# A change to a kernel

A Trainium2 kernel in raw Bass. Each change is traced through the code before it is run; then its result is given, and at the end why.

## The inputs

From the reference program:

~~~python
kernel_name = 'mk_perceiver_d1_seqx_r4_e643f4'
~~~

The reference program's inputs, by name, type and shape:

~~~text
x: float32 [32, 64, 256]
ctx_1024: float32 [32, 1601, 256]
_lenS2: int32 [32]
L0_xattn_Wk: float32 [256, 256]
L0_xattn_bk: float32 [256]
L0_xattn_Wq: float32 [256, 256]
L0_xattn_bq: float32 [256]
L0_xattn_Wv: float32 [256, 256]
L0_xattn_bv: float32 [256]
L0_attn_W_w: float32 [768, 256]
L0_attn_W_b: float32 [768]
L0_attn_proj_w: float32 [256, 256]
L0_attn_proj_b: float32 [256]
L0_attn_ln_g: float32 [256]
L0_attn_ln_b: float32 [256]
L0_attn_rpb: float32 [1023, 16]
L0_ffn_w_gate: float32 [768, 256]
L0_ffn_w_up: float32 [768, 256]
L0_ffn_w_down: float32 [256, 768]
~~~

## The kernel

This version passes the check below. Parts that the changes do not touch are left out, as marked.

~~~python
from contextlib import ExitStack
import numpy as np
import concourse.bass as bass
from concourse import mybir
ALU = mybir.AluOpType
ACT = mybir.ActivationFunctionType
AX = mybir.AxisListType
F32 = mybir.dt.float32
F16 = mybir.dt.float16
I32 = mybir.dt.int32
P = 128
B, SQ, D, H = 32, 64, 256, 16
DH = D // H
LK = 1601
KT = D // P
ROWS = B * SQ
TILES = ROWS // P
PAIRS = H // 2
NT = -(-LK // P)
LAST = LK - (NT - 1) * P
CH = 512
HALF = 2 * CH
NCH = -(-LK // CH)
W_SCALE = 256.0
MASK = 32768.0
ROW_M, ROW_MASK, KROWS = 96, 104, 105
LN_EPS = 1e-5
ROUND = 12582912.0
VW = DH + 1
def chunk(c):
    return c * CH, min((c + 1) * CH, LK)
C_ID, C_HM, C_EXT, C_DM, C_IQ = 0, 128, 130, 131, 139
C_ALL = C_IQ + SQ
def constants():
    c = np.zeros((P, C_ALL), np.float32)
    p = np.arange(P)
    c[:, C_ID:C_ID + P] = np.eye(P)
    for a in range(2):
        c[:, C_HM + a] = (p % 32) // DH == a
    c[ROW_MASK, C_EXT] = MASK
    for j in range(PAIRS):
        c[ROW_M + j, C_DM + j] = -1.0
# ... lines 43 to 61 stand in the diff
PER = {k: sum(x[0] == k for x in SCHEDULE) for k in ("Q", "K", "V", "MX", "MT", "OT", "ST", "PV", "CH")}
RING = 3
def inverse_deviation(dve, ve, sd, r, t, step, sqrt_ready, first):
    dve.wait_ge(sqrt_ready, 1)
    dve.reciprocal(r, sd).then_inc(step, 1)
    dve.wait_ge(step, first + 1)
    dve.tensor_tensor(t, r, r, ALU.mult).then_inc(step, 1)
    dve.wait_ge(step, first + 2)
    dve.tensor_tensor(t, t, ve, ALU.mult).then_inc(step, 1)
    dve.wait_ge(step, first + 3)
    dve.tensor_scalar(t, t, -0.5, 1.5, ALU.mult, ALU.add).then_inc(step, 1)
    dve.wait_ge(step, first + 4)
    dve.tensor_tensor(r, r, t, ALU.mult).then_inc(step, 1)
    dve.wait_ge(step, first + 5)
def cross_attention(nc, sb, ctx, dram):
    def alloc(name, shape, dt):
        return ctx.enter_context(nc.sbuf_tensor(name, shape, dt))
    def psum(name, shape):
        return ctx.enter_context(nc.psum_tensor(name, shape, F32))
# ... lines 81 to 94 stand in the diff
    WV_LO = alloc("WV_LO", [P, KT, D], F16)
    BQ = alloc("BQ", [P, PAIRS], F32)
    BK = alloc("BK", [P, KT], F32)
    BV = alloc("BV", [P, D], F32)
    LENI = alloc("LENI", [P, B], I32)
    LEN = alloc("LEN", [P, B], F32)
    LENP = alloc("LENP", [B, 1], F32)
    LENPI = alloc("LENPI", [B, 1], I32)
    CTX = alloc("CTX", [P, KT, LK], F32)
    CTX_HI = alloc("CTX_HI", [P, 2, KT, LK], F16)
    CTX_LO = alloc("CTX_LO", [P, 2, KT, LK], F16)
# ... lines 106 to 112 stand in the diff
    Q1 = alloc("Q1", [P, PAIRS, SQ], F32)
    Q2 = alloc("Q2", [P, PAIRS, SQ], F32)
    QU = alloc("QU", [P, PAIRS, SQ], F16)
    MXP = alloc("MXP", [P, PAIRS, NCH], F32)
    MCOL = alloc("MCOL", [P, P], F32)
    OSB = alloc("OSB", [P, 4, SQ], F32)
    RDEN = alloc("RDEN", [P, H], F32)
    OTMP = alloc("OTMP", [P, H, DH], F32)
# ... lines 121 to 134 stand in the diff
    v_ps, v_sb = sem("v_ps"), sem("v_sb")
    q_ps, q_step = sem("q_ps"), sem("q_step")
    mx_ps, mx_done, m_col, m_ps, m_rows = (sem(s) for s in ("mx_ps", "mx_done", "m_col", "m_ps", "m_rows"))
    s_ps, p_sb, pv_done, o_sb, o_ps, o_step = (sem(s) for s in ("s_ps", "p_sb", "pv_done", "o_sb", "o_ps", "o_step"))
    QSTEPS, OSTEPS = 7, 4
    A_DMAS, B_DMAS = 13, 12
    def need(eng, s, value):
        if isinstance(value, int) and value <= 0:
            return
        eng.wait_ge(s, value)
    def free_bank(eng, b, pos, skipped):
        n, p = b, pos
        while True:
            p -= RING
            if p < 0:
                n, p = n - 1, max(q for q in range(len(UNITS)) if q % RING == pos % RING)
                if isinstance(n, int) and n < -1:
# ... lines 152 to 156 left out
        if kind == "K":
            need(eng, k_hi, PER["K"] * m + i + 1)
            need(eng, k_32, PER["K"] * m + i + 1)
        elif kind == "V":
            need(eng, v_sb, PER["V"] * m + i + 1)
        elif kind == "Q":
            need(eng, q_step, QSTEPS * m + 1)
        elif kind == "MX":
            need(eng, mx_done, PER["MX"] * m + i + 1)
        elif kind == "MT":
            need(eng, m_rows, m + 1)
        elif kind == "OT":
            need(eng, o_step, OSTEPS * (n - 1) + 2)
    def skip_for(b):
        def skipped(kind, n):
            if isinstance(n, int):
                if kind == "OT":
                    return n < 1
                return n >= B - 1
            return False
        return skipped
    def items(b, attend, prepare, split):
        for kind, i in SCHEDULE:
            if kind in ("ST", "PV") and not attend:
                continue
            if kind in ("Q", "K", "V", "MX", "MT") and not prepare:
                continue
            if kind == "CH" and not split:
                continue
            if kind == "OT" and isinstance(b, int) and b < 1:
                continue
            yield kind, i, (UNITS.index((kind, i)) if (kind, i) in UNITS else None)
    def run(eng, body):
        body(-1, 1, False, True, False)
        body(0, 0, True, True, True)
        body(0, 1, True, True, True)
        with eng.Fori(1, B // 2 - 1) as g:
            body(g, 0, True, True, True)
            body(g, 1, True, True, True)
        body(B // 2 - 1, 0, True, True, False)
        body(B // 2 - 1, 1, True, False, False)
# ... lines 198 to 223 stand in the diff
        def stack(n, u, half):
            lo, hi = (0, HALF) if half == 0 else (HALF, LK)
            s = stk_a if half == 0 else stk_b
            if half == 0:
                sp.wait_ge(mask_out, 16)
                need(sp, s_ps, NT * (n - 1))
            need(sp, k_lo, PER["K"] * n + 4 * (half + 1))
            if half == 0:
                sp.dma_start(STK[u][ROW_MASK:ROW_MASK + 1, :, :],
                             dram["kmask"][bass.ds(n, 1), :].rearrange("a (o t) -> a o t", o=1).broadcast_to([1, PAIRS, LK]))\
                    .then_inc(s, 16)
            for c in range(4):
                rows = slice(32 * c, 32 * c + 32)
# ... lines 237 to 244 stand in the diff
                load(b + 2)
            if prepare:
                stack(b + 1, 1 - u, 0)
                stack(b + 1, 1 - u, 1)
# ... lines 249 to 257 stand in the diff
            pool.wait_ge(k_32, PER["K"] * n + i + 1)
            if i < 4:
                need(pool, stk_a, 16 * A_DMAS * n)
            else:
                need(pool, stk_b, 16 * B_DMAS * n)
            pool.tensor_tensor(K_LO[:, i % 2, lo:hi], K32[:, i % 2, 0:hi - lo], K_HI[:, i % 2, lo:hi],
                               ALU.subtract).then_inc(k_lo, 1)
        def ctx_low(n, u, half):
            lo, hi = (0, HALF) if half == 0 else (HALF, LK)
# ... lines 267 to 272 stand in the diff
        ctx_low(1, 1, 1)
        def body(g, u, attend, prepare, split):
            b = 2 * g + u
            for kind, i, _ in items(b, attend, prepare, split):
                if kind == "K":
                    k_low(b + 1, i)
                elif kind == "CH":
                    ctx_low(b + 2, u, i)
        run(pool, body)
    @block.tensor
    def _(pe):
        pe.wait_ge(in_cst, 16)
# ... lines 285 to 300 stand in the diff
            skipped = skip_for(b)
            for kind, i, pos in items(b, attend, prepare, split):
                if pos is not None:
                    if kind == "OT":
                        pe.wait_ge(in_cst, 16)
                    free_bank(pe, b, pos, skipped)
                    bank = W_PS[pos % RING]
                if kind == "ST":
                    par = (u + i) % 2
                    if i == 0:
                        pe.wait_ge(m_rows, b + 1)
                    need(pe, p_sb, NT * b + i - 1)
                    m = P if i < NT - 1 else LAST
                    for j in range(PAIRS):
                        last = pe.matmul(S_PS[par][0:m, j * 2 * SQ:(j + 1) * 2 * SQ],
                                         STK[u][0:KROWS, j, i * P:i * P + m], QS[0:KROWS, u, j, :, :],
                                         start=True, stop=True)
                    last.then_inc(s_ps, 1)
                elif kind == "PV":
# ... lines 320 to 324 left out
                    for h in range(H):
                        r = 32 * (h % 4)
                        last = pe.matmul(O_PS[r:r + VW, (h // 4) * SQ:(h // 4 + 1) * SQ],
                                         V[u][0:m, i, h, :], PR[0:m, par, h * SQ:(h + 1) * SQ],
                                         start=(i == 0 and h < 4), stop=(i == NT - 1), skip_group_check=True)
                    last.then_inc(pv_done, 1)
                elif kind == "K":
                    c, m = i // 2, i % 2
                    lo, hi = chunk(c)
                    pe.wait_ge(ctx_lo, 2 * n + (1 if c < 2 else 2))
                    parts = [(WK_HI, CTX_HI), (WK_HI, CTX_LO), (WK_LO, CTX_HI)]
                    for e, (a, c_) in enumerate([(x, k) for x in parts for k in range(KT)]):
                        last = pe.matmul(bank[:, 0:hi - lo], a[0][:, c_, m * P:(m + 1) * P], a[1][:, w, c_, lo:hi],
                                         start=(e == 0), stop=(e == 5))
                    last.then_inc(k_ps, 1)
                elif kind == "V":
                    for s in range(2 if i < 6 else 1):
                        t = 2 * i + s
                        lo, hi = t * P, min((t + 1) * P, LK)
                        parts = [(CTX_HI, WV_HI), (CTX_HI, WV_LO), (CTX_LO, WV_HI)]
                        for e, (a, k) in enumerate([(x, k) for k in range(KT) for x in parts]):
                            last = pe.matmul(bank[0:hi - lo, s * D:(s + 1) * D], a[0][:, w, k, lo:hi], a[1][:, k, :],
                                             start=(e == 0), stop=(e == 5), skip_group_check=True)
# ... lines 348 to 356 stand in the diff
                    if i == 0:
                        pe.wait_ge(stk_a, 16 * A_DMAS * (n + 1))
                        pe.wait_ge(q_step, QSTEPS * (n + 1))
                    if i == 16:
                        pe.wait_ge(stk_b, 16 * B_DMAS * (n + 1))
                    if i < 24:
                        lo, hi = chunk(i // 8)
                        todo = [(i % 8, 0)]
                    else:
                        lo, hi = chunk(3)
                        todo = [((i - 24) * 4 + s, s) for s in range(4)]
                    for j, s in todo:
                        last = pe.matmul(bank[:, s * LAST:s * LAST + hi - lo], QS[0:KROWS, w, j, :, :],
                                         STK[w][0:KROWS, j, lo:hi], start=True, stop=True, skip_group_check=True)
                    last.then_inc(mx_ps, 1)
                elif kind == "MT":
                    pe.wait_ge(m_col, n + 1)
                    pe.transpose(bank[:, 0:P], MCOL[:, :], CST[:, C_ID:C_ID + P]).then_inc(m_ps, 1)
                elif kind == "OT":
                    pe.wait_ge(o_sb, b)
                    for g in range(4):
                        last = pe.transpose(bank[0:SQ, g * P:(g + 1) * P], OSB[:, g, :], CST[:, C_ID:C_ID + P])
                    last.then_inc(o_ps, 1)
        run(pe, body)
        pe.wait_ge(o_sb, B)
        pe.wait_ge(o_step, OSTEPS * (B - 2) + 2)
        for g in range(4):
            last = pe.transpose(W_PS[0][0:SQ, g * P:(g + 1) * P], OSB[:, g, :], CST[:, C_ID:C_ID + P])
        last.then_inc(o_ps, 1)
    @block.scalar
# ... lines 387 to 394 stand in the diff
            nc.scalar.activation(OSB[:, :, :], O_PS[:, 0:4 * SQ].rearrange("p (g q) -> p g q", g=4), ACT.Copy)\
                .then_inc(o_sb, 1)
        def body(g, u, attend, prepare, split):
            b = 2 * g + u
            n, w = b + 1, 1 - u
            for kind, i, pos in items(b, attend, prepare, split):
                bank = W_PS[pos % RING] if pos is not None else None
                if kind == "ST":
                    par = (u + i) % 2
                    m = P if i < NT - 1 else LAST
                    act.wait_ge(s_ps, NT * b + i + 1)
                    need(act, pv_done, NT * b + i - 1)
                    nc.scalar.activation(PR[0:m, par, :], S_PS[par][0:m, :], ACT.Exp).then_inc(p_sb, 1)
                elif kind == "K":
                    lo, hi = chunk(i // 2)
                    act.wait_ge(k_ps, PER["K"] * n + i + 1)
                    if i < 4:
# ... lines 412 to 419 stand in the diff
                    act.wait_ge(v_ps, PER["V"] * n + i + 1)
                    need(act, pv_done, NT * (n - 1))
                    t0, t1, m = (2 * i, 2 * i + 2, P) if i < 6 else (12, 13, LAST)
                    nc.scalar.activation(V[w][0:m, t0:t1, :, 0:DH],
                                         bank[0:m, 0:(t1 - t0) * D].rearrange("p (t h d) -> p t h d", t=t1 - t0, h=H),
                                         ACT.Copy, scale=1 / W_SCALE).then_inc(v_sb, 1)
            if attend:
                o_copy(b)
# ... lines 428 to 446 stand in the diff
        dve.wait_ge(ln_stat, TILES)
        for t in range(TILES):
# ... lines 449 to 462 stand in the diff
            need(dve, v_ps, PER["V"] * (n - 1))
            dve.tensor_copy(CTX_HI[:, u, :, lo:hi], CTX[:, :, lo:hi]).then_inc(ctx_hi, 1)
        ctx_high(0, 0, 0)
        ctx_high(0, 0, 1)
# ... lines 467 to 480 stand in the diff
            q = QSTEPS * n
# ... lines 482 to 488 stand in the diff
            dve.scalar_tensor_tensor(Q2[:, :, :], iq, LEN[:, col], Q1[:, :, :], ALU.is_lt, ALU.mult).then_inc(q_step, 1)
            dve.wait_ge(q_step, q + 2)
            dve.tensor_copy(QU[0:96], Q2[0:96]).then_inc(q_step, 1)
            dve.wait_ge(q_step, q + 3)
            dve.tensor_tensor(QU[64:96], Q2[64:96], QU[64:96], ALU.subtract).then_inc(q_step, 1)
            dve.wait_ge(q_step, q + 4)
            need(dve, s_ps, NT * (n - 1))
            for a in range(2):
                dve.tensor_scalar(QS[0:96, w, :, a, :], QU[0:96], CST[0:96, C_HM + a:C_HM + a + 1], None,
                                  ALU.mult).then_inc(q_step, 1)
            ie = CST[ROW_M:P, C_IQ:C_IQ + SQ].unsqueeze(1).broadcast_to([32, H, SQ])
            dve.tensor_scalar(QS[ROW_M:P, w, :, :, :].rearrange("p j a q -> p (j a) q"), ie, LEN[ROW_M:P, col],
                              CST[ROW_M:P, C_EXT:C_EXT + 1], ALU.is_lt, ALU.mult).then_inc(q_step, 1)
        def part_max(n, i, bank):
            dve.wait_ge(mx_ps, PER["MX"] * n + i + 1)
            if i == 0:
                need(dve, m_col, n)
            if i < 24:
                dve.tensor_reduce(MXP[:, i % 8, i // 8:i // 8 + 1], bank[:, :], AX.X, ALU.max).then_inc(mx_done, 1)
            else:
                g = 4 * (i - 24)
                dve.tensor_reduce(MXP[:, g:g + 4, 3], bank[:, 0:4 * LAST].rearrange("p (j t) -> p j t", j=4),
                                  AX.X, ALU.max).then_inc(mx_done, 1)
            if i == PER["MX"] - 1:
                dve.wait_ge(mx_done, PER["MX"] * (n + 1))
                need(dve, m_ps, n)
                dve.tensor_reduce(MCOL[:, ROW_M:ROW_M + PAIRS], MXP[:, :, :], AX.X, ALU.max).then_inc(m_col, 1)
        def max_rows(n, w, bank):
            dve.wait_ge(m_ps, n + 1)
            rows = slice(ROW_M, ROW_M + PAIRS)
            dve.tensor_tensor(QS[rows, w].rearrange("p j a q -> p j (a q)"),
                              bank[rows, 0:P].unsqueeze(1).broadcast_to([PAIRS, PAIRS, P]),
                              CST[rows, C_DM:C_DM + PAIRS].unsqueeze(2).broadcast_to([PAIRS, PAIRS, P]),
                              ALU.mult).then_inc(m_rows, 1)
        def out_rows(b, u, tile, bank):
            o = OSTEPS * b
            rows = slice(64 * u, 64 * u + 64)
            dve.wait_ge(o_ps, b + 1)
            if not isinstance(b, int) or b > 0:
                dve.wait_ge(o_step, o)
            heads = bank[0:SQ, :].rearrange("p (h d) -> p h d", h=H)
            dve.reciprocal(RDEN[rows, :], heads[:, :, DH]).then_inc(o_step, 1)
            dve.wait_ge(o_step, o + 1)
            dve.tensor_tensor(OTMP[rows], heads[:, :, 0:DH], RDEN[rows, :].unsqueeze(2).broadcast_to([SQ, H, DH]),
                              ALU.mult).then_inc(o_step, 1)
            dve.wait_ge(o_step, o + 2)
            o2 = OTMP[rows].rearrange("p h d -> p (h d)")
            dve.tensor_tensor(o2, o2, BV[rows, :], ALU.add).then_inc(o_step, 1)
            dve.wait_ge(o_step, o + 3)
# ... lines 538 to 544 stand in the diff
            for kind, i, pos in items(b, attend, prepare, split):
                bank = W_PS[pos % RING] if pos is not None else None
                if kind == "K":
                    lo, hi = chunk(i // 2)
                    dve.wait_ge(k_hi, PER["K"] * n + i + 1)
                    need(dve, k_lo, PER["K"] * n + i - 1)
                    dve.tensor_scalar(K32[:, i % 2, 0:hi - lo], bank[:, 0:hi - lo], 1 / W_SCALE, BK[:, i % 2:i % 2 + 1],
                                      ALU.mult, ALU.add).then_inc(k_32, 1)
                elif kind == "Q":
                    query_rows(n, w, bank, bass.ds(n, 1))
                elif kind == "MX":
                    part_max(n, i, bank)
                elif kind == "MT":
                    max_rows(n, w, bank)
                elif kind == "OT":
                    out_rows(b - 1, 1 - u, g - 1 + u, bank)
                elif kind == "CH":
                    ctx_high(b + 2, u, i)
        run(dve, body)
        out_rows(B - 1, 1, TILES - 1, W_PS[0])
def layer_norm(dve, x, y, stat, mv, ve, sd, r, t, step, root_ready, base=0):
    for i in range(TILES):
        dve.bn_stats(stat[:, i, :], x[:, i, :]).then_inc(step, 1)
    dve.wait_ge(step, base + TILES)
    for i in range(TILES):
        dve.bn_aggr(mv[:, i, :], stat[:, i, :]).then_inc(step, 1)
    dve.wait_ge(step, base + 2 * TILES)
    dve.tensor_scalar(ve, mv[:, :, 1], LN_EPS, None, ALU.add).then_inc(step, 1)
    inverse_deviation(dve, ve, sd, r, t, step, root_ready, base + 2 * TILES + 1)
    for i in range(TILES):
        dve.tensor_scalar(y[:, i, :], x[:, i, :], mv[:, i, 0:1], r[:, i:i + 1], ALU.subtract, ALU.mult).then_inc(step, 1)
    return base + 3 * TILES + 6
LN_ROOT = 2 * TILES + 1
def self_attention(nc, sb, ctx, dram):
    def alloc(name, shape, dt):
        return ctx.enter_context(nc.sbuf_tensor(name, shape, dt))
    def psum(name, shape):
        return ctx.enter_context(nc.psum_tensor(name, shape, F32))
    def sem(name):
        return ctx.enter_context(nc.semaphore(name))
    X, CST = sb["X"], sb["CST"]
    XN = alloc("XN2", [P, TILES, D], F32)
    XHI = alloc("XHI", [P, KT, ROWS], F16)
    XLO = alloc("XLO", [P, KT, ROWS], F16)
# ... lines 589 to 591 left out
    WRAW = alloc("WRAW2", [P, KT, 3 * D], F32)
    WHI = alloc("WHI2", [P, KT, 3 * D], F16)
    WLO = alloc("WLO2", [P, KT, 3 * D], F16)
# ... lines 595 to 597 left out
    WP = alloc("WP", [P, 4, D], F32)
    BIAS = alloc("BIAS", [P, PAIRS, SQ], F32)
    QK_HI = alloc("QK_HI", [P, 4, ROWS], F16)
    QK_LO = alloc("QK_LO", [P, 4, ROWS], F16)
    QK32 = alloc("QK32", [P, 2, CH], F32)
    V = alloc("V2", [P, TILES, D], F32)
    VS = alloc("VS", [P, 2, 2, D], F32)
    SK = alloc("SK", [96, PAIRS, ROWS], F16)
    SQS = alloc("SQS", [96, PAIRS, ROWS], F16)
    QZ = alloc("QZ", [96, 2, PAIRS, 2, 2, SQ], F16)
    T = alloc("T", [P, 2, PAIRS, 2, SQ], F32)
    MX = alloc("MX2", [P, 2, PAIRS, 2], F32)
    SM = alloc("SM2", [P, 2, PAIRS, 2], F32)
    PT = XHI[:, :, :].rearrange("p k r -> p (k r)").bitcast(F32).rearrange("p (u j r) -> p u j r", u=2, j=PAIRS)
    OT = XLO[:, 0, :].bitcast(F32).rearrange("p (u g r) -> p u g r", u=2, g=4)
    S_PS = [psum(f"S2_PS{i}", [P, 1024]) for i in range(2)]
    T_PS = psum("T2_PS", [P, 1024])
    O_PS = psum("O2_PS", [P, 512])
    Y_PS = psum("Y2_PS", [P, 512])
    RINGS = [S_PS[0][:, 0:512], S_PS[0][:, 512:1024], S_PS[1][:, 0:512], S_PS[1][:, 512:1024]]
# ... lines 618 to 620 left out
    sm = {s: sem(s) for s in names}
# ... lines 622 to 624 left out
    def _(sp):
        sp.dma_start(WRAW[:, :, :], dram["w_t"].rearrange("(k p) n -> p k n", p=P)).then_inc(sm["in_w2"], 16)
        sp.dma_start(BQK[:, :], dram["bqk"]).then_inc(sm["in_small"], 16)
        for tile, name in ((BV, "bv2"), (BP, "bp"), (LG, "ln_g"), (LB, "ln_b")):
            sp.dma_start(tile[:, :], dram[name].rearrange("(a d) -> a d", a=1).broadcast_to([P, D])).then_inc(sm["in_small"], 16)
        sp.dma_start(BIAS[:, :, :], dram["bias"]).then_inc(sm["in_small"], 16)
        sp.dma_start(WP[:, :, :], dram["wp"]).then_inc(sm["in_wp"], 16)
        sp.wait_ge(sm["qk_hi"], 16)
        sp.wait_ge(sm["qk_lo"], 16)
        for dst, m0, parts in ((SK, 2, (QK_HI, QK_LO, QK_HI)), (SQS, 0, (QK_HI, QK_HI, QK_LO))):
# ... lines 635 to 638 left out
        sp.wait_ge(sm["stacked"], 16 * 24)
# ... lines 640 to 654 left out
    def _(pe):
        for t in range(TILES):
# ... lines 657 to 659 left out
            for k in range(KT):
                last = pe.transpose(RINGS[t // 2 % 2][:, (2 * k + t % 2) * P:(2 * k + t % 2 + 1) * P],
                                    XN[:, t, k * P:(k + 1) * P], CST[:, C_ID:C_ID + P])
            last.then_inc(sm["tr_ps"], 1)
        pe.wait_ge(sm["w2"], 3)
        for i in range(16):
            m, lo = i % 4, i // 4 * CH
# ... lines 667 to 669 left out
            parts = [(WHI, XHI), (WHI, XLO), (WLO, XHI)]
            for e, (a, k) in enumerate([(x, k) for x in parts for k in range(KT)]):
                last = pe.matmul(RINGS[2 + i % 2], a[0][:, k, m * P:(m + 1) * P], a[1][:, k, lo:lo + CH],
                                 start=(e == 0), stop=(e == 5))
            last.then_inc(sm["qk_ps"], 1)
        for v in range(TILES // 2):
# ... lines 676 to 679 left out
            for s in range(2):
                lo = (2 * v + s) * P
                parts = [(XHI, WHI), (XHI, WLO), (XLO, WHI)]
                for e, (a, k) in enumerate([(x, k) for k in range(KT) for x in parts]):
                    last = pe.matmul(RINGS[v % 2][:, s * D:(s + 1) * D], a[0][:, k, lo:lo + P], a[1][:, k, 2 * D:3 * D],
                                     start=(e == 0), stop=(e == 5), skip_group_check=True)
            last.then_inc(sm["v2_ps"], 1)
# ... lines 687 to 691 left out
        def body(s, u):
            if live(s, 0):
                pe.wait_ge(sm["qz"], 2 * s + 2)
                need(pe, sm["t_a"], 2 * s - 2)
                for j in range(PAIRS):
                    for w in range(2):
                        last = pe.matmul(S_PS[u][:, (2 * j + w) * SQ:(2 * j + w + 1) * SQ],
                                         QZ[:, u, j, w, :, :],
                                         SK[:, j, bass.ds(s * P + w * SQ, SQ)], start=True, stop=True, skip_group_check=True)
                last.then_inc(sm["s2_ps"], 1)
            if live(s, 1):
# ... lines 703 to 705 left out
                for j in range(PAIRS):
                    last = pe.transpose(T_PS[:, j * P:(j + 1) * P], T[:, 1 - u, j, :, :].rearrange("p w k -> p (w k)"),
                                        CST[:, C_ID:C_ID + P])
                last.then_inc(sm["p2_ps"], 1)
            if live(s, 2):
# ... lines 711 to 714 left out
                for w in range(2):
                    for h in range(H):
                        r = 32 * (h % 4)
                        last = pe.matmul(O_PS[r:r + DH, (h // 4) * P + w * SQ:(h // 4) * P + (w + 1) * SQ],
# ... lines 719 to 721 left out
                last.then_inc(sm["pv2"], 1)
            if live(s, 3):
# ... lines 724 to 726 left out
                for g in range(4):
                    last = pe.matmul(Y_PS[:, 0:D], OT[:, 1 - u, g, :], WP[:, g, :], start=(g == 0), stop=(g == 3))
                last.then_inc(sm["y_ps"], 1)
        steps(pe, body)
    @block.scalar
    def _(act):
        act.wait_ge(sm["ln2"], LN_ROOT)
        nc.scalar.activation(SD[:, :], VE[:, :], ACT.Sqrt).then_inc(sm["root2"], 1)
        for v in range(TILES // 2):
            act.wait_ge(sm["tr_ps"], 2 * v + 2)
            nc.scalar.activation(XHI[:, :, 2 * v * P:(2 * v + 2) * P], RINGS[v % 2].rearrange("p (k r) -> p k r", k=KT),
                                 ACT.Copy).then_inc(sm["tr_hi"], 1)
        act.wait_ge(sm["in_small"], 16 * N_SMALL)
        for i in range(16):
            m, lo = i % 4, i // 4 * CH
            act.wait_ge(sm["qk_ps"], i + 1)
            nc.scalar.activation(QK_HI[:, m, lo:lo + CH], RINGS[2 + i % 2], ACT.Identity,
                                 bias=BQK[:, m:m + 1], scale=1 / W_SCALE).then_inc(sm["qk_hi"], 1)
# ... lines 745 to 764 left out
    def _(pool):
# ... lines 766 to 771 left out
        for i in range(16):
            m, lo = i % 4, i // 4 * CH
# ... lines 774 to 779 left out
        def body(s, u):
            if live(s, 1):
                t = s - 1
                pool.wait_ge(sm["t_sum"], 2 * t + 2)
                pool.tensor_tensor(T[:, 1 - u], T[:, 1 - u], SM[:, 1 - u].unsqueeze(3).broadcast_to([P, PAIRS, 2, SQ]),
                                   ALU.mult).then_inc(sm["t_norm"], 1)
            if live(s, 0):
                pool.wait_ge(sm["t_max"], s + 1)
                pool.tensor_tensor(T[:, u], T[:, u], MX[:, u].unsqueeze(3).broadcast_to([P, PAIRS, 2, SQ]),
                                   ALU.subtract).then_inc(sm["t_sub"], 1)
# ... lines 790 to 793 left out
    def _(dve):
        layer_norm(dve, X, XN, STAT, MV, VE[:, :], SD[:, :], RS[:, :], VT[:, :], sm["ln2"], sm["root2"])
        dve.wait_ge(sm["in_w2"], 16)
        dve.tensor_scalar(WRAW[:, :, :], WRAW[:, :, :], W_SCALE, None, ALU.mult).then_inc(sm["w2"], 1)
        dve.wait_ge(sm["w2"], 1)
        dve.tensor_copy(WHI[:, :, :], WRAW[:, :, :]).then_inc(sm["w2"], 1)
        dve.wait_ge(sm["w2"], 2)
        dve.tensor_tensor(WLO[:, :, :], WRAW[:, :, :], WHI[:, :, :], ALU.subtract).then_inc(sm["w2"], 1)
        for v in range(TILES // 2):
            cols = slice(2 * v * P, (2 * v + 2) * P)
            dve.wait_ge(sm["tr_hi"], v + 1)
            dve.tensor_tensor(XLO[:, :, cols], RINGS[v % 2].rearrange("p (k r) -> p k r", k=KT), XHI[:, :, cols],
                              ALU.subtract).then_inc(sm["tr_lo"], 1)
# ... lines 807 to 817 left out
        for v in range(TILES // 2):
            dve.wait_ge(sm["v2_ps"], v + 1)
            dve.scalar_tensor_tensor(V[:, 2 * v:2 * v + 2, :], RINGS[v % 2].rearrange("p (t d) -> p t d", t=2), 1 / W_SCALE,
                                     BV[:, :].unsqueeze(1).broadcast_to([P, 2, D]), ALU.mult, ALU.add).then_inc(sm["v2_sb"], 1)
# ... lines 822 to 825 left out
        def body(s, u):
            if live(s, 0):
                need(dve, sm["s2_ps"], s - 1)
                for a in range(2):
                    dve.tensor_scalar(QZ[:, u, :, :, a, :], SQS[:, :, bass.ds(s * P, P)].rearrange("p j (w q) -> p j w q", w=2), CST[0:96, C_HM + a:C_HM + a + 1],
                                      None, ALU.mult).then_inc(sm["qz"], 1)
            if live(s, 2):
                t = s - 2
                need(dve, sm["pv2"], t - 1)
                for w in range(2):
                    rows = slice(64 * w, 64 * w + 64)
# ... lines 837 to 850 left out
            if live(s, 0):
                dve.wait_ge(sm["s2_ps"], s + 1)
                need(dve, sm["p2_ps"], s - 1)
                for w in range(2):
                    dve.scalar_tensor_tensor(T[:, u, :, w, :],
                                             S_PS[u][:, :].rearrange("p (j w k) -> p j w k", j=PAIRS, w=2)[:, :, w, :],
                                             1 / 16, BIAS[:, :, :], ALU.mult, ALU.add).then_inc(sm["t_a"], 1)
                dve.wait_ge(sm["t_a"], 2 * s + 2)
                need(dve, sm["t_sub"], s - 1)
                dve.tensor_reduce(MX[:, u], T[:, u], AX.X, ALU.max).then_inc(sm["t_max"], 1)
# ... lines 861 to 876 left out
def feed_forward(nc, sb, ctx, dram):
    def alloc(name, shape, dt):
        return ctx.enter_context(nc.sbuf_tensor(name, shape, dt))
    def psum(name, shape):
        return ctx.enter_context(nc.psum_tensor(name, shape, F32))
    X, CST = sb["X"], sb["CST"]
    NBLK = INNER * D // P // WBLOCK
    XN = alloc("XN3", [P, TILES, D], F32)
    XT = alloc("XT3", [P, KT, ROWS], F32)
# ... lines 886 to 893 left out
    WDT = alloc("WDT", [P, FT, D], F32)
    U = alloc("U", [P, FT, ROWS], F32)
    G = alloc("G", [P, FT, ROWS], F32)
# ... lines 897 to 905 left out
    W_PS = [psum(f"W3_PS{i}", [P, 512]) for i in range(6)]
# ... lines 907 to 924 left out
    def _(sp):
# ... lines 926 to 929 left out
        for i in range(TILES // 4):
            sp.wait_ge(sm["dn_sb"], 4 * i + 4)
            sp.dma_start(dram["out"][4 * i * P:(4 * i + 4) * P, :].rearrange("(t p) d -> p t d", p=P), X[:, 4 * i:4 * i + 4, :])\
                .then_inc(sm["out3"], 16)
        sp.wait_ge(sm["out3"], 16 * (TILES // 4))
    @block.gpsimd
    def _(pool):
        for w in range(3):
# ... lines 938 to 942 left out
            pool.tensor_tensor(blk, blk, wide(WI), ALU.mult).then_inc(sm["w_step"], 1)
            pool.wait_ge(sm["w_step"], n + 1)
            pool.tensor_scalar(blk, blk, ROUND, None, ALU.add).then_inc(sm["w_step"], 1)
            pool.wait_ge(sm["w_step"], n + 2)
            pool.tensor_scalar(blk, blk, ROUND, None, ALU.subtract).then_inc(sm["w_step"], 1)
            pool.wait_ge(sm["w_step"], n + 3)
            pool.tensor_scalar(blk, blk, -W_MAX - 1, W_MAX, ALU.max, ALU.min).then_inc(sm["w_step"], 1)
            pool.wait_ge(sm["w_step"], n + 4)
            pool.tensor_tensor(blk, blk, wide(WS), ALU.mult).then_inc(sm["w_step"], 2)
# ... lines 952 to 955 left out
    def _(pe):
        count = [0]
        def turn_weight(w):
            dst, outs, ins = weights[w]
            pe.wait_ge(sm["w_step"], WSTEPS * (w + 1))
            for k, os in groups(w):
# ... lines 962 to 964 left out
                for e, o in enumerate(os):
                    last = pe.transpose(W_PS[n % 2][:, e * P:(e + 1) * P],
# ... lines 967 to 978 left out
        for t in range(TILES):
# ... lines 980 to 982 left out
            for k in range(KT):
                last = pe.transpose(W_PS[2 + t // 2 % 2][:, (2 * k + t % 2) * P:(2 * k + t % 2 + 1) * P],
                                    XN[:, t, k * P:(k + 1) * P], CST[:, C_ID:C_ID + P])
            last.then_inc(sm["xt_ps"], 1)
        def inner(w, wt, ps, sbuf, i):
            f, c = i // 4, i % 4
            for k in range(KT):
                last = pe.matmul(W_PS[i % 6][:, :], wt[:, k, f * P:(f + 1) * P], XT[:, k, c * CH:(c + 1) * CH],
# ... lines 991 to 1016 left out
        for t in range(TILES):
# ... lines 1018 to 1020 left out
            for f in range(FT):
                last = pe.matmul(W_PS[t % 6][:, 0:D], G[:, f, t * P:(t + 1) * P], WDT[:, f, :],
# ... lines 1023 to 1025 left out
    def _(act):
# ... lines 1027 to 1060 left out
        for c in range(4):
            cols = slice(c * CH, (c + 1) * CH)
# ... lines 1063 to 1065 left out
    def _(dve):
# ... lines 1067 to 1157 left out
        for c in range(4):
            cols = slice(c * CH, (c + 1) * CH)
# ... lines 1160 to 1165 left out
def program(nc, out, **dram):
    with ExitStack() as top:
        kmask = nc.dram_tensor("kmask", (B, LK), F16).ap()
        sb = {"X": top.enter_context(nc.sbuf_tensor("X", [P, TILES, D], F32)),
              "CST": top.enter_context(nc.sbuf_tensor("CST", [P, C_ALL], F32))}
        dram = dict(dram, kmask=kmask, out=out)
# ... lines 1172 to 1177 left out
def projection_rows(w):
    rows = np.zeros((4, 32, 4, D), w.dtype)
# ... lines 1180 to 1184 left out
def arrays_of(inp):
    c = np.ascontiguousarray
    return dict(
# ... lines 1188 to 1190 left out
        wk_t=c(np.asarray(inp["L0_xattn_Wk"]).T), bk=c(np.asarray(inp["L0_xattn_bk"]).reshape(KT, P).T),
        wq_t=c(np.asarray(inp["L0_xattn_Wq"]).T), bq=c(np.tile(np.asarray(inp["L0_xattn_bq"]).reshape(PAIRS, 32).T, (4, 1))),
        wv_t=c(np.asarray(inp["L0_xattn_Wv"]).T), bv=c(inp["L0_xattn_bv"]),
# ... lines 1194 to 1198 left out
        cst=constants(), tok=np.arange(LK, dtype=np.float32).reshape(1, LK))
# ... lines 1200 to 1212 left out
~~~

## The check

Each version is built for the chip and then run in the instruction-level simulator with its race detector on. The run must end, and the outputs must be finite and agree with the reference within bounds. A version can fail by a data race, a semaphore race, a deadlock, NaN or inf, wrong values, a read of memory that it has not written, or a refusal by the build. The simulator fills memory that was never written with NaN and refuses most reads of bytes that still belong to an earlier tile. The race detector takes semaphore waits and drains, with what follows from them, as order. Queue order serves between TensorE's matmuls and transposes, except in the row-tile case below; on another engine it does not order a compute instruction's write after an earlier compute instruction's read, whatever the distance. It also counts as data races, when nothing orders them, two engines on one PSUM bank and 32-partition quadrant, reads included; two matmuls from different row tiles of one tiling mode into one bank and quadrant; and two Pool instructions in which different Q7 cores both read or both write the same 16 partitions, the cores being counted from each operand's start partition. A wait on an engine's compute instruction covers its earlier compute instructions. Most reads of SBUF or PSUM bytes last written under another tensor's name are refused, padding included.

## Change 1, to the kernel above

~~~diff
--- before.py
+++ after.py
@@ -43,19 +43,19 @@
     c[:, C_IQ:C_IQ + SQ] = np.arange(SQ)
     return c
 SCHEDULE = [
-    ("ST", 0), ("OT", 0), ("Q", 0), ("K", 0),
-    ("ST", 1), ("K", 1), ("PV", 0), ("K", 2),
-    ("ST", 2), ("K", 3), ("PV", 1), ("K", 4),
-    ("ST", 3), ("K", 5), ("PV", 2), ("V", 0),
-    ("ST", 4), ("K", 6), ("PV", 3), ("K", 7), ("CH", 0),
-    ("ST", 5), ("MX", 0), ("MX", 1), ("V", 1), ("PV", 4), ("MX", 2), ("MX", 3), ("CH", 1),
-    ("ST", 6), ("MX", 4), ("MX", 5), ("PV", 5), ("V", 2), ("MX", 6), ("MX", 7),
-    ("ST", 7), ("MX", 8), ("MX", 9), ("V", 3), ("PV", 6), ("MX", 10), ("MX", 11),
-    ("ST", 8), ("MX", 12), ("MX", 13), ("PV", 7), ("V", 4), ("MX", 14), ("MX", 15),
-    ("ST", 9), ("MX", 16), ("MX", 17), ("MX", 18), ("PV", 8), ("MX", 19), ("MX", 20),
-    ("ST", 10), ("MX", 21), ("MX", 22), ("V", 5), ("PV", 9), ("MX", 23), ("MX", 24), ("MX", 25),
-    ("ST", 11), ("PV", 10),
-    ("ST", 12), ("MT", 0), ("PV", 11), ("V", 6),
+    ("ST", 0), ("K", 0), ("OT", 0), ("K", 1),
+    ("ST", 1), ("K", 2), ("PV", 0), ("K", 3),
+    ("ST", 2), ("K", 4), ("PV", 1), ("K", 5),
+    ("ST", 3), ("K", 6), ("K", 7), ("PV", 2), ("CH", 0),
+    ("ST", 4), ("Q", 0), ("V", 0), ("PV", 3), ("V", 1), ("CH", 1),
+    ("ST", 5), ("V", 2), ("MX", 0), ("MX", 1), ("PV", 4), ("MX", 2),
+    ("ST", 6), ("MX", 3), ("MX", 4), ("PV", 5), ("MX", 5), ("V", 3), ("MX", 6),
+    ("ST", 7), ("MX", 7), ("MX", 8), ("PV", 6), ("MX", 9), ("MX", 10),
+    ("ST", 8), ("MX", 11), ("V", 4), ("MX", 12), ("MX", 13), ("PV", 7), ("MX", 14),
+    ("ST", 9), ("MX", 15), ("MX", 16), ("PV", 8), ("MX", 17), ("V", 5), ("MX", 18),
+    ("ST", 10), ("MX", 19), ("MX", 20), ("PV", 9), ("MX", 21), ("MX", 22),
+    ("ST", 11), ("MX", 23), ("PV", 10), ("MX", 24), ("V", 6), ("MX", 25),
+    ("ST", 12), ("PV", 11), ("MT", 0),
     ("PV", 12),
 ]
 UNITS = [x for x in SCHEDULE if x[0] in ("Q", "K", "V", "MX", "MT", "OT")]
@@ -81,14 +81,15 @@
     def sem(name):
         return ctx.enter_context(nc.semaphore(name))
     X, CST = sb["X"], sb["CST"]
-    XNT = alloc("XNT", [P, KT, ROWS], F32)
+    XT_HI = alloc("XT_HI", [P, KT, ROWS], F16)
+    XT_LO = alloc("XT_LO", [P, KT, ROWS], F16)
     XN = alloc("XN", [P, 2, D], F32)
     STAT = alloc("STAT", [P, TILES, 6], F32)
     MV = alloc("MV", [P, TILES, 2], F32)
     RSTD = alloc("RSTD", [P, TILES], F32)
     VE, SD, VT = alloc("VE", [P, TILES], F32), alloc("SD", [P, TILES], F32), alloc("VT", [P, TILES], F32)
-    WQ = alloc("WQ", [P, KT, PAIRS, 4, 32], F32)
-    WRAW = alloc("WRAW", [P, KT, D], F32)
+    WQ_HI = alloc("WQ_HI", [P, KT, PAIRS, 4, 32], F16)
+    WQ_LO = alloc("WQ_LO", [P, KT, PAIRS, 4, 32], F16)
     WK_HI = alloc("WK_HI", [P, KT, D], F16)
     WK_LO = alloc("WK_LO", [P, KT, D], F16)
     WV_HI = alloc("WV_HI", [P, KT, D], F16)
@@ -106,7 +107,8 @@
     K_HI = alloc("K_HI", [P, KT, LK], F16)
     K_LO = alloc("K_LO", [P, KT, LK], F16)
     K32 = alloc("K32", [P, 2, CH], F32)
-    STK = [alloc(f"STK{u}", [P, PAIRS, LK], F16) for u in range(2)]
+    STK_MEM = [alloc(f"STK{u}", [P, PAIRS * LK], F16) for u in range(2)]
+    STK = [mem[:, :].rearrange("p (j t) -> p j t", j=PAIRS) for mem in STK_MEM]
     V = [alloc(f"V{u}", [P, NT, H, VW], F32) for u in range(2)]
     PR = alloc("PR", [P, 2, H * SQ], F32)
     QS = alloc("QS", [P, 2, PAIRS, 2, SQ], F16)
@@ -121,14 +123,16 @@
     S_PS = [psum(f"S_PS{i}", [P, H * SQ]) for i in range(2)]
     O_PS = psum("O_PS", [P, 512])
     W_PS = [psum(f"W_PS{i}", [P, 512]) for i in range(RING)]
-    KM = CTX[0:B, 0, :]
-    TOKI = CTX[0:B, 1, :]
-    KMH = K_HI[0:B, 0, :]
-    in_x, in_cst, in_w, in_b, in_tok, in_ctx = (sem(s) for s in ("in_x", "in_cst", "in_w", "in_b", "in_tok", "in_ctx"))
+    V1 = V[1][0:B].rearrange("p t h v -> p (t h v)")
+    TOKI = V1[:, 0:LK]
+    KMH = V1[:, LK + 1:2 * LK + 1].bitcast(F16)[:, 0:LK]
+    PRF = PR[:, :, :].rearrange("p a r -> p (a r)")
+    W_RAW = [PRF[:, i * KT * D:(i + 1) * KT * D].rearrange("p (k n) -> p k n", k=KT) for i in range(3)]
+    in_x, in_cst, in_wq, in_b, in_tok, in_ctx = (sem(s) for s in ("in_x", "in_cst", "in_wq", "in_b", "in_tok", "in_ctx"))
     in_wk, in_wv = sem("in_wk"), sem("in_wv")
-    ln_step, ln_stat, xn_ready, xnt_ps, xnt_ready = (sem(s) for s in ("ln_step", "ln_stat", "xn_ready", "xnt_ps", "xnt_ready"))
+    ln_step, ln_stat, xn_ready, xt_ps, xt_hi, xt_lo = (sem(s) for s in ("ln_step", "ln_stat", "xn_ready", "xt_ps", "xt_hi", "xt_lo"))
     w_step, mask_ready, mask_out, init_done, pool_init = (sem(s) for s in ("w_step", "mask_ready", "mask_out", "init_done", "pool_init"))
-    root_ready = sem("root_ready")
+    root_ready, wq_spread = sem("root_ready"), sem("wq_spread")
     ctx_hi, ctx_lo = sem("ctx_hi"), sem("ctx_lo")
     k_ps, k_hi, k_32, k_lo = sem("k_ps"), sem("k_hi"), sem("k_32"), sem("k_lo")
     stk_a, stk_b = sem("stk_a"), sem("stk_b")
@@ -198,26 +202,17 @@
     block = ctx.enter_context(nc.Block())
     @block.sync
     def _(sp):
+        for i, (name, landed) in enumerate((("wk_t", in_wk), ("wq_t", in_wq), ("wv_t", in_wv))):
+            sp.dma_start(W_RAW[i], dram[name].rearrange("(k p) n -> p k n", p=P)).then_inc(landed, 16)
         sp.dma_start(X[:, :, :], dram["x"].rearrange("(t p) d -> p t d", p=P)).then_inc(in_x, 16)
-        sp.dma_start(CST[:, :], dram["cst"]).then_inc(in_cst, 16)
-        sp.dma_start(CTX[0:B, 1, :], dram["tok"].broadcast_to([B, LK])).then_inc(in_tok, 16)
+        sp.dma_start(TOKI, dram["tok"].broadcast_to([B, LK])).then_inc(in_tok, 16)
         sp.dma_start(LENI[:, :], dram["lens"].broadcast_to([P, B])).then_inc(in_b, 16)
         sp.dma_start(LENPI[:, :], dram["lens"].rearrange("a b -> b a")).then_inc(in_b, 16)
         sp.dma_start(BQ[:, :], dram["bq"]).then_inc(in_b, 16)
         sp.dma_start(BK[:, :], dram["bk"]).then_inc(in_b, 16)
         sp.dma_start(BV[:, :], dram["bv"].rearrange("(a d) -> a d", a=1).broadcast_to([P, D])).then_inc(in_b, 16)
-        wq = dram["wq_t"].rearrange("(k p) (j n) -> p k j n", p=P, n=32)
-        for k in range(KT):
-            for c in range(4):
-                sp.dma_start(WQ[:, k, :, c, :], wq[:, k]).then_inc(in_w, 16)
-        sp.dma_start(WRAW[:, :, :], dram["wk_t"].rearrange("(k p) n -> p k n", p=P)).then_inc(in_wk, 16)
-        sp.wait_ge(mask_ready, 1)
-        sp.dma_start(dram["kmask"], KMH).then_inc(mask_out, 16)
-        sp.wait_ge(w_step, 3)
-        sp.dma_start(WRAW[:, :, :], dram["wv_t"].rearrange("(k p) n -> p k n", p=P)).then_inc(in_wv, 16)
         def load(n):
             need(sp, ctx_lo, 2 * n)
-            sp.wait_ge(mask_ready, 1)
             for k in range(KT):
                 sp.dma_start(CTX[:, k, :], dram["ctx_t"][bass.ds(n, 1), k * P:(k + 1) * P, :].rearrange("a p t -> p (a t)"))\
                     .then_inc(in_ctx, 16)
@@ -237,8 +232,11 @@
                 for q, part in enumerate((K_HI, K_LO, K_HI)):
                     sp.dma_start(STK[u][32 * q:32 * q + 32, c::4, lo:hi], part[rows, :, lo:hi]).then_inc(s, 16)
         load(0)
+        sp.dma_start(CST[:, :], dram["cst"]).then_inc(in_cst, 16)
+        sp.wait_ge(mask_ready, 1)
+        sp.dma_start(dram["kmask"], KMH).then_inc(mask_out, 16)
         load(1)
-        sp.wait_ge(init_done, 6)
+        sp.wait_ge(pool_init, 5)
         def body(g, u, attend, prepare, split):
             b = 2 * g + u
             if split:
@@ -249,9 +247,16 @@
         run(sp, body)
     @block.gpsimd
     def _(pool):
+        pool.memset(MCOL[:, :], 0.0).then_inc(pool_init, 1)
+        ones = float(np.ones(2, np.float16).view(np.float32)[0])
         for u in range(2):
-            pool.memset(V[u][:, :, :, DH:VW], 1.0).then_inc(pool_init, 1)
-        pool.memset(MCOL[:, :], 0.0).then_inc(pool_init, 1)
+            pool.wait_ge(pool_init, u + 1)
+            pool.memset(STK_MEM[u][ROW_M:ROW_MASK, :].bitcast(F32), ones).then_inc(pool_init, 1)
+        pool.wait_ge(pool_init, 3)
+        pool.memset(V[0][:, :, :, DH:VW], 1.0).then_inc(pool_init, 1)
+        pool.wait_ge(pool_init, 4)
+        pool.wait_ge(mask_out, 16)
+        pool.memset(V[1][:, :, :, DH:VW], 1.0).then_inc(pool_init, 1)
         def k_low(n, i):
             lo, hi = chunk(i // 2)
             pool.wait_ge(k_hi, PER["K"] * n + i + 1)
@@ -267,6 +272,7 @@
             pool.wait_ge(ctx_hi, 2 * n + half + 1)
             pool.tensor_tensor(CTX_LO[:, u, :, lo:hi], CTX[:, :, lo:hi], CTX_HI[:, u, :, lo:hi],
                                ALU.subtract).then_inc(ctx_lo, 1)
+        pool.wait_ge(pool_init, 5)
         ctx_low(0, 0, 0)
         ctx_low(0, 0, 1)
         ctx_low(1, 1, 0)
@@ -285,16 +291,16 @@
         for t in range(TILES):
             pe.wait_ge(xn_ready, t + 1)
             if t % 2 == 0 and t >= 4:
-                pe.wait_ge(xnt_ready, t // 2 - 1)
+                pe.wait_ge(xt_lo, t // 2 - 1)
             for k in range(KT):
                 last = pe.transpose(W_PS[t // 2 % 2][:, (2 * k + t % 2) * P:(2 * k + t % 2 + 1) * P],
                                     XN[:, t % 2, k * P:(k + 1) * P], CST[:, C_ID:C_ID + P])
-            last.then_inc(xnt_ps, 1)
-        pe.wait_ge(xnt_ready, TILES // 2)
-        pe.wait_ge(in_w, 16 * 8)
-        pe.wait_ge(w_step, 6)
-        pe.wait_ge(init_done, 6)
-        pe.wait_ge(pool_init, 3)
+            last.then_inc(xt_ps, 1)
+        pe.wait_ge(xt_lo, TILES // 2)
+        pe.wait_ge(wq_spread, 2)
+        pe.wait_ge(w_step, 9)
+        pe.wait_ge(init_done, 2)
+        pe.wait_ge(pool_init, 5)
         def body(g, u, attend, prepare, split):
             b = 2 * g + u
             n, w = b + 1, 1 - u
@@ -348,9 +354,10 @@
                     last.then_inc(v_ps, 1)
                 elif kind == "Q":
                     for j in range(PAIRS):
-                        for k in range(KT):
-                            last = pe.matmul(bank[:, j * SQ:(j + 1) * SQ], WQ[:, k, j, :, :],
-                                             XNT[:, k, bass.ds(n * SQ, SQ)], start=(k == 0), stop=(k == KT - 1),
+                        parts = [(WQ_HI, XT_HI), (WQ_HI, XT_LO), (WQ_LO, XT_HI)]
+                        for e, (a, k) in enumerate([(x, k) for x in parts for k in range(KT)]):
+                            last = pe.matmul(bank[:, j * SQ:(j + 1) * SQ], a[0][:, k, j, :, :],
+                                             a[1][:, k, bass.ds(n * SQ, SQ)], start=(e == 0), stop=(e == 5),
                                              skip_group_check=True)
                     last.then_inc(q_ps, 1)
                 elif kind == "MX":
@@ -387,8 +394,18 @@
     def _(act):
         act.wait_ge(ln_stat, 2 * TILES + 1)
         nc.scalar.activation(SD[:, :], VE[:, :], ACT.Sqrt).then_inc(root_ready, 1)
+        act.wait_ge(w_step, 6)
+        for w in (WQ_HI, WQ_LO):
+            rows = w[:, :, :, :, :].rearrange("p k j c n -> p (k j) c n")
+            nc.scalar.activation(rows[:, :, 1:4, :], rows[:, :, 0:1, :].broadcast_to([P, KT * PAIRS, 3, 32]), ACT.Copy)\
+                .then_inc(wq_spread, 1)
+        for v in range(TILES // 2):
+            act.wait_ge(xt_ps, 2 * v + 2)
+            nc.scalar.activation(XT_HI[:, :, 2 * v * P:(2 * v + 2) * P], W_PS[v % 2][:, :].rearrange("p (k r) -> p k r", k=KT),
+                                 ACT.Copy).then_inc(xt_hi, 1)
         act.wait_ge(in_b, 16 * 5)
-        act.wait_ge(pool_init, 2)
+        act.wait_ge(w_step, 9)
+        act.wait_ge(pool_init, 5)
         def o_copy(b):
             act.wait_ge(pv_done, NT * (b + 1))
             need(act, o_ps, b)
@@ -412,8 +429,6 @@
                         need(act, stk_a, 16 * A_DMAS * n)
                     else:
                         need(act, stk_b, 16 * B_DMAS * n)
-                    if isinstance(n, int) and n == 0 and i == 0:
-                        act.wait_ge(mask_out, 16)
                     nc.scalar.activation(K_HI[:, i % 2, lo:hi], bank[:, 0:hi - lo], ACT.Identity,
                                          bias=BK[:, i % 2:i % 2 + 1], scale=1 / W_SCALE).then_inc(k_hi, 1)
                 elif kind == "V":
@@ -428,19 +443,18 @@
         run(act, body)
     @block.vector
     def _(dve):
-        dve.memset(STK[0][ROW_M:P, :, :], 0.0).then_inc(init_done, 1)
-        dve.memset(STK[1][ROW_M:P, :, :], 0.0).then_inc(init_done, 1)
-        dve.wait_ge(init_done, 2)
-        dve.memset(STK[0][ROW_M:ROW_MASK, :, :], 1.0).then_inc(init_done, 1)
-        dve.memset(STK[1][ROW_M:ROW_MASK, :, :], 1.0).then_inc(init_done, 1)
         dve.memset(O_PS[:, :], 0.0).then_inc(init_done, 1)
-        dve.wait_ge(in_b, 16 * 5)
-        dve.tensor_copy(LEN[:, :], LENI[:, :]).then_inc(init_done, 1)
-        dve.tensor_scalar(BQ[:, :], BQ[:, :], 0.25, None, ALU.mult).then_inc(ln_step, 1)
-        dve.tensor_copy(LENP[:, :], LENPI[:, :]).then_inc(ln_step, 1)
-        dve.wait_ge(ln_step, 2)
-        dve.wait_ge(in_tok, 16)
-        dve.tensor_scalar(KMH, TOKI, LENP[:, 0:1], -MASK, ALU.is_ge, ALU.mult).then_inc(mask_ready, 1)
+        def split_w(step, raw, hi, lo, landed):
+            dve.wait_ge(landed, 16)
+            dve.tensor_scalar(raw, raw, W_SCALE, None, ALU.mult).then_inc(w_step, 1)
+            dve.wait_ge(w_step, step + 1)
+            dve.tensor_copy(hi, raw).then_inc(w_step, 1)
+            dve.wait_ge(w_step, step + 2)
+            dve.tensor_tensor(lo, raw, hi, ALU.subtract).then_inc(w_step, 1)
+        split_w(0, W_RAW[0], WK_HI[:, :, :], WK_LO[:, :, :], in_wk)
+        wq = W_RAW[1].rearrange("p k (j n) -> p (k j) n", n=32)
+        split_w(3, wq, *(w[:, :, :, 0, :].rearrange("p k j n -> p (k j) n") for w in (WQ_HI, WQ_LO)), in_wq)
+        split_w(6, W_RAW[2], WV_HI[:, :, :], WV_LO[:, :, :], in_wv)
         dve.wait_ge(in_x, 16)
         for t in range(TILES):
             dve.bn_stats(STAT[:, t, :], X[:, t, :]).then_inc(ln_stat, 1)
@@ -449,14 +463,13 @@
             dve.bn_aggr(MV[:, t, :], STAT[:, t, :]).then_inc(ln_stat, 1)
         dve.wait_ge(ln_stat, 2 * TILES)
         dve.tensor_scalar(VE[:, :], MV[:, :, 1], LN_EPS, None, ALU.add).then_inc(ln_stat, 1)
-        def split_w(step, hi, lo, landed):
-            dve.wait_ge(landed, 16)
-            dve.tensor_scalar(WRAW[:, :, :], WRAW[:, :, :], W_SCALE, None, ALU.mult).then_inc(w_step, 1)
-            dve.wait_ge(w_step, step + 1)
-            dve.tensor_copy(hi[:, :, :], WRAW[:, :, :]).then_inc(w_step, 1)
-            dve.wait_ge(w_step, step + 2)
-            dve.tensor_tensor(lo[:, :, :], WRAW[:, :, :], hi[:, :, :], ALU.subtract).then_inc(w_step, 1)
-        split_w(0, WK_HI, WK_LO, in_wk)
+        dve.wait_ge(in_b, 16 * 5)
+        dve.tensor_copy(LEN[:, :], LENI[:, :]).then_inc(init_done, 1)
+        dve.tensor_scalar(BQ[:, :], BQ[:, :], 0.25, None, ALU.mult).then_inc(ln_step, 1)
+        dve.tensor_copy(LENP[:, :], LENPI[:, :]).then_inc(ln_step, 1)
+        dve.wait_ge(ln_step, 2)
+        dve.wait_ge(in_tok, 16)
+        dve.tensor_scalar(KMH, TOKI, LENP[:, 0:1], -MASK, ALU.is_ge, ALU.mult).then_inc(mask_ready, 1)
         def ctx_high(n, u, half):
             lo, hi = (0, HALF) if half == 0 else (HALF, LK)
             dve.wait_ge(in_ctx, 16 * KT * (n + 1))
@@ -467,14 +480,14 @@
         inverse_deviation(dve, VE[:, :], SD[:, :], RSTD[:, :], VT[:, :], ln_stat, root_ready, 2 * TILES + 1)
         for t in range(TILES):
             if t >= 2:
-                dve.wait_ge(xnt_ps, t - 1)
+                dve.wait_ge(xt_ps, t - 1)
             dve.tensor_scalar(XN[:, t % 2, :], X[:, t, :], MV[:, t, 0:1], RSTD[:, t:t + 1],
                               ALU.subtract, ALU.mult).then_inc(xn_ready, 1)
             if t % 2:
-                dve.wait_ge(xnt_ps, t + 1)
-                dve.tensor_copy(XNT[:, :, (t - 1) * P:(t + 1) * P],
-                                W_PS[t // 2 % 2][:, :].rearrange("p (k r) -> p k r", k=KT)).then_inc(xnt_ready, 1)
-        split_w(3, WV_HI, WV_LO, in_wv)
+                cols = slice((t - 1) * P, (t + 1) * P)
+                dve.wait_ge(xt_hi, t // 2 + 1)
+                dve.tensor_tensor(XT_LO[:, :, cols], W_PS[t // 2 % 2][:, :].rearrange("p (k r) -> p k r", k=KT),
+                                  XT_HI[:, :, cols], ALU.subtract).then_inc(xt_lo, 1)
         ctx_high(1, 1, 0)
         ctx_high(1, 1, 1)
         def query_rows(n, w, bank, col):
@@ -482,7 +495,7 @@
             dve.wait_ge(q_ps, n + 1)
             if not isinstance(n, int) or n > 0:
                 dve.wait_ge(q_step, q)
-            dve.scalar_tensor_tensor(Q1[:, :, :], bank[:, :].rearrange("p (j q) -> p j q", j=PAIRS), 0.25,
+            dve.scalar_tensor_tensor(Q1[:, :, :], bank[:, :].rearrange("p (j q) -> p j q", j=PAIRS), 0.25 / W_SCALE,
                                      BQ[:, :].unsqueeze(2).broadcast_to([P, PAIRS, SQ]), ALU.mult, ALU.add).then_inc(q_step, 1)
             dve.wait_ge(q_step, q + 1)
             iq = CST[:, C_IQ:C_IQ + SQ].unsqueeze(1).broadcast_to([P, PAIRS, SQ])
@@ -538,7 +551,7 @@
             xr = X[rows, bass.ds(tile, 1), :].rearrange("p a d -> p (a d)")
             dve.tensor_tensor(xr, xr, o2, ALU.add).then_inc(o_step, 1)
         dve.wait_ge(in_cst, 16)
-        dve.wait_ge(init_done, 6)
+        dve.wait_ge(init_done, 2)
         def body(g, u, attend, prepare, split):
             b = 2 * g + u
             n, w = b + 1, 1 - u
~~~

### Trace

1. Hunks in order.
 - `SCHEDULE` is reordered: K first, OT second, Q after K 7, V spread out, MT after PV 11. This alters most `pos % RING` banks.
 - `XNT` becomes F16 `XT_HI`/`XT_LO`, `WQ` becomes `WQ_HI`/`WQ_LO`, and `WRAW` goes.
 - `STK` becomes a view of the flat `STK_MEM`.
 - `TOKI` and `KMH` move into `V[1]`, and the raw weights into `PR`. Semaphores are renamed; `wq_spread`, `xt_hi` and `xt_lo` are new.
 - sync: DMA order changes, `load` loses its `mask_ready` wait, and `pool_init` 5 replaces `init_done` 6.
 - gpsimd: five memsets in a chain, then a wait before `ctx_low`.
 - tensor: new start waits and a three-part Q product.
 - scalar: WQ spread and XT_HI copies; the K_HI wait on `mask_out` goes.
 - vector: three `split_w` first, mask work later, XT_LO subtraction, `0.25 / W_SCALE`, `init_done` 2.

2. Schedule contents. K 0-7, V 0-6, MX 0-25 (3+4+4+4+4+4+3=26), ST and PV 0-12, and one each of Q, MT, OT, plus CH 0 and 1. `PER` is unchanged. UNITS has 44 entries: K0=0, OT=1, K1=2, K7=8, Q=9, V0=10, V2=12, MX0=13, V6=41, MX25=42, MT=43.

3. Banks in a loop body, b=2. K0 at pos 0 wraps to pos 42 (MX25 of the previous body) in bank 0. OT wraps to 43 (MT), waiting on `m_rows`. K1 wraps to 41 (V6), waiting on `v_sb`. K3 at pos 4 waits for OT with `OSTEPS * (n - 1) + 2`, the reciprocal and product that read the bank. V2 at 12 waits on Q's first step. At b=0 OT is skipped, so K3 falls back to MT of body -1. At b=31 only OT remains, in bank 1 after MT of body 30. Lines 152-156 are left out; the visible branches give these values.

4. Does the tail's fixed `W_PS[0]` still work now that OT sits in bank 1? The last user of bank 0 is MX25 of body 30, read by Vector. The tail waits for `o_step` 4*30+2, a later Vector instruction, and a wait covers that engine's earlier ones. `out_rows(B - 1, ..., W_PS[0])` names the same bank. No conflict arises.

5. Circular waits in the new order, body b.
 - PE: ST0, K0, OT. OT needs `o_sb` b, raised by `o_copy(b-1)` at the end of Scalar's previous body. Vector meets K0, then OT, then K1, as PE issues them.
 - ST i needs `p_sb` 13b+i-1, and exp i needs `pv_done` 13b+i-1. PV i-2 precedes ST i everywhere (PV 10 before ST 12).
 - CH 0 waits for `v_ps` 7(b+1), from the previous body, and for `in_ctx`, whose load needs `ctx_lo` 2(b+2), from the previous body or start-up.
 - Pool's K7 still precedes CH, so `k_lo` reaches 8(n+1) before Pool can block there. SP issues `load(b + 2)` before the stacks, so CH cannot wait on the stacks.
 - MX0 needs 13 DMAs (1+12) and `q_step` 7(n+1). Q precedes it on PE and on Vector. MX16 needs the 12 of half B.
 - MT needs `m_col` after MX25. The next body's ST0 needs `m_rows`; MT stands before it on both engines.
 No cycle is left.

6. Start-up cycles. SP issues weights, x, tok, the five `in_b` DMAs, load(0), CST, and then waits on `mask_ready`. Vector needs only `in_wk`, `in_wq`, `in_wv`, `in_x`, `in_b` and `in_tok`, all issued earlier. `mask_out` then releases Pool's fifth memset; `ctx_low(0,...)` gives `ctx_lo` 2, which load(1) wants. Scalar's `w_step` 6 comes before the LN steps on Vector. Root, transposes, `xt_hi` and `xt_lo` proceed in turn; PE at t=4 needs `xt_lo` 1, made after t=1. All of it can move.

7. Transpose banks. t=0,1 use bank 0. Scalar reads it after `xt_ps` 2, Vector after `xt_hi` 1, and PE rewrites it at t=4 after `xt_lo` 1. At t=14, `xt_lo` 6 covers pair 5, the last in bank 1. No two engines share a bank unordered, so the collision the Trainium skill describes in "PSUM — Partial Sum Buffer" does not occur.

8. Mask scratch. V[1] has 13*16*17=3536 fp32 per partition; TOKI takes 0:1601, and KMH starts at 1602 and ends within 3203. The views are disjoint and 4-byte aligned. Does anything overwrite them early? Pool's V[1] memset waits for `mask_out` 16, which follows the Vector read. Scalar writes V[1] only after `pool_init` 5. `K_HI` and `CTX` no longer hold the mask, so the two removed waits guard nothing. The DRAM read of `kmask` keeps `sp.wait_ge(mask_out, 16)` in `stack`.

9. Raw weights in PR. 3*512=1536 of 2048 words. The first Exp into PR follows Scalar's `w_step` 9, after every Vector access. Each `split_w` has waits between scale, copy and subtract, and the three regions differ.

10. WQ. `(k j)` merges in the raw view (strides 256 and 32) and in slot 0 (1024 and 128). Slot c then n matches the old per-c copies. Scalar copies slot 0 to 1:4 after `w_step` 6, in a pattern of 16, 3, 32; PE waits for `wq_spread` 2. Every column is written before use.

11. Q product. Six matmuls per j into 64 columns, `start=(e == 0)`. Groups follow one another, so a later start clears the bits only of finished groups. W_SCALE is undone by `0.25 / W_SCALE`, and BQ keeps its own 0.25. The dropped low-by-low term is about 2^-22. Values hold.

12. STK. The flat row is 12808 F16, hence 6404 F32; the packed value 0x3C003C00 is two F16 ones. Rows 96-103 get ones, 104 comes by DMA, and 105-127 lose their zeros. Is a row above 104 read? Both matmuls slice `0:KROWS`, with KROWS 105. It is not.

13. Pool cores. A memset starting at 96 uses core 0 for partitions that MCOL's and V's memsets give to core 6. The chain of waits 1, 2, 3, 4 and then 5 before `ctx_low` orders every pair.

14. Remaining readers. PE waits for `init_done` 2 (O_PS memset, LEN) and `pool_init` 5. SP's stack DMAs follow `pool_init` 5. Vector's MCOL write follows `mx_ps`, so PE's `pool_init` wait. CST is read by PE and Vector after `in_cst`. SBUF: F16 pairs equal the old F32 sizes and WRAW's 2 KiB is gone.

15. Weighing. No fault was found. The riskiest new access is the mask scratch inside V[1]; `pool.wait_ge(mask_out, 16)` before its memset closes it, with the tail's bank 0 next. The forecast is a pass, with some doubt over the unseen lines of `free_bank` and PV.

Verdict before the run: it passes the check (chance of passing: 88 in 100).

### Result

The version passed the check.

## Why change 1 passed

A near version failed with a data race:

~~~text
RaceCondition: Serialization hazard (Pool instruction with Q7 core 6 writing SBUF partitions 96-111 then Pool instruction with Q7 core 0 writing SBUF partitions 96-111): the earlier instruction is Pool instruction #5 and engine Pool is only synchronized with Pool instructions through #4 when the current instruction issues; two Q7 cores both reading, or both writing, the same 16 SBUF partitions at the same time can corrupt data and hang the Pool engine (seen on trn2 hardware). Make the Pool engine wait for the earlier instruction's completion before it issues the current one.
Earlier instruction:
[cut]
~~~

From that version to this one (the hunks that bear on the fault; 2 others are left out):

~~~diff
--- before.py
+++ after.py
@@ -251,6 +251,9 @@
         ones = float(np.ones(2, np.float16).view(np.float32)[0])
         for u in range(2):
+            pool.wait_ge(pool_init, u + 1)
             pool.memset(STK_MEM[u][ROW_M:ROW_MASK, :].bitcast(F32), ones).then_inc(pool_init, 1)
+        pool.wait_ge(pool_init, 3)
         pool.memset(V[0][:, :, :, DH:VW], 1.0).then_inc(pool_init, 1)
+        pool.wait_ge(pool_init, 4)
         pool.wait_ge(mask_out, 16)
         pool.memset(V[1][:, :, :, DH:VW], 1.0).then_inc(pool_init, 1)
~~~

The likeliest break is in Pool's start-up memsets. `pool.memset(MCOL[:, :], 0.0)` starts at partition 0, so core 6 writes partitions 96-111. `pool.memset(STK_MEM[u][ROW_M:ROW_MASK, :].bitcast(F32), ones)` starts at `ROW_M`, 96, so core 0 writes there. The buffers differ; the rule, from the message and the stated check, concerns two Q7 cores both writing the same 16 partitions. "GPSIMD Engine Reference" adds that consecutive Pool instructions are not a barrier between cores.

`pool.wait_ge(pool_init, u + 1)` keeps this right: value 1 before the first STK memset, 2 before the second. `pool.wait_ge(pool_init, 3)` then orders the second STK memset before the V[0] memset, which again starts at 0.

The near version lacked these waits. Its message names core 6 first, then core 0. Among the printed Pool instructions of this block only the MCOL memset is a start-0 writer ahead of a start-96 one, so the pair is likely MCOL then STK0. The waits for 4 and 5 separate start-0 instructions and are not needed against this hazard. Two other hunks between the versions are not printed, but the message concerns only Pool instructions.

The trace in hindsight. Step 13 decided it: it set core 0 from a start at 96 against core 6 and closed the pairs with the chain of waits. Step 15 ranked the mask scratch in `V[1]` as the riskiest access, while the near version's run failed at the place step 13 had closed.

Recounted and right: 44 units, MX25 at 42 and MT at 43, 3536 words in `V[1]` with `KMH` ending within 3203, 6404 F32 words in an STK row, and 122 for the tail's `o_step` wait.

Step 3 rested partly on left-out lines of `free_bank`, and step 15 kept doubt over those and the PV lines; the pass settles both for the simulator. Behaviour on a chip is not run.

To carry over. When Pool memsets over different buffers start at different partitions, recount which Q7 core serves each 16-partition group from each operand's start, and look for a completion wait between any two where different cores write the same group.
